# A change to a kernel

A Trainium2 kernel in Tile. Each change is traced through the code before it is run; then its result is given, and at the end why.

## The inputs

From the reference program:

~~~python
kernel_name = 'mk_adj_preln_d2_adj_256_fd6e89'
def setup_inputs(seed: int = 0):
    np.random.seed(seed)
    _w = jnp.asarray
    def _rec_inputs():
        import jax
        import jax.numpy as jnp
        _gk = jax.random.key(seed)
        x = -0.0002928 + 1 * jax.random.normal(jax.random.fold_in(_gk, 1), (16, 1024, 256), jnp.float32)
        _a = jax.random.bernoulli(jax.random.fold_in(_gk, 2), 0.0078125, (1024, 1024))
        _a = jnp.logical_or(_a, jnp.swapaxes(_a, -1, -2))
        _a = jnp.logical_or(_a, jnp.eye(1024, dtype=bool))
        _af = _a.astype(jnp.float32)
        _af = _af * jax.random.uniform(jax.random.fold_in(_gk, 3), (1024, 1024), jnp.float32, 0.05, 5.06092)
        adj = _af
        return x, adj
    x, adj = _rec_inputs()
    def _L0_gnn_setup():
        import jax, jax.numpy as jnp
        import numpy as np
        HEADS = 4
        key = jax.random.key(seed)
        k1, k2, k3 = jax.random.split(key, 3)
        B, N, C = (16, 1024, 256)
        x = jax.random.normal(k1, (B, N, C), dtype=jnp.float32)
        para = jnp.ones((1, C, 32, 32), dtype=jnp.float32)
        adj = jax.random.normal(k2, (N, N), dtype=jnp.float32)
        kv_w = jax.random.normal(k3, (C, 2 * C), dtype=jnp.float32) * 0.02
        return {'x': x, 'para': para, 'adj': adj, 'kv_w': kv_w}
    _L0_gnn_all = _L0_gnn_setup()
    _L0_gnn_in = {k: v for k, v in _L0_gnn_all.items() if k in ('para', 'kv_w', )}
    del _L0_gnn_all
    def _L1_gnn_setup():
        import jax, jax.numpy as jnp
        import numpy as np
        EPS = 1e-05
        def _batchnorm(x, gamma, beta):
            mu = jnp.mean(x, axis=0)
            var = jnp.var(x, axis=0)
            return (x - mu) * jax.lax.rsqrt(var + EPS) * gamma + beta
        key = jax.random.key(seed)
        ks = jax.random.split(key, 4)
        b, n, d, h, o = (32, 2048, 256, 512, 256)
        features = jax.random.normal(ks[0], (b, n, d), dtype=jnp.float32)
        A = jax.random.uniform(ks[1], (n, n), dtype=jnp.float32)
        lim1 = float(np.sqrt(6.0 / (d + h)))
        W1 = jax.random.uniform(ks[2], (h, d), minval=-lim1, maxval=lim1, dtype=jnp.float32)
        b1 = jnp.zeros((h,), jnp.float32)
        lim2 = float(np.sqrt(6.0 / (h + o)))
        W2 = jax.random.uniform(ks[3], (o, h), minval=-lim2, maxval=lim2, dtype=jnp.float32)
        b2 = jnp.zeros((o,), jnp.float32)
        g1 = jnp.ones((h,), jnp.float32)
        be1 = jnp.zeros((h,), jnp.float32)
        g2 = jnp.ones((o,), jnp.float32)
        be2 = jnp.zeros((o,), jnp.float32)
        return {'features': features, 'A': A, 'W1': W1, 'b1': b1, 'g1': g1, 'be1': be1, 'W2': W2, 'b2': b2, 'g2': g2, 'be2': be2}
    _L1_gnn_all = _L1_gnn_setup()
    _L1_gnn_in = {k: v for k, v in _L1_gnn_all.items() if k in ('W1', 'b1', 'g1', 'be1', 'W2', 'b2', 'g2', 'be2', )}
    del _L1_gnn_all
    return {
        "x": x,
        "adj": adj,
        "L0_gnn_para": _L0_gnn_in["para"],
        "L0_gnn_kv_w": _L0_gnn_in["kv_w"],
        "L1_gnn_W1": _L1_gnn_in["W1"],
        "L1_gnn_b1": _L1_gnn_in["b1"],
        "L1_gnn_g1": _L1_gnn_in["g1"],
        "L1_gnn_be1": _L1_gnn_in["be1"],
        "L1_gnn_W2": _L1_gnn_in["W2"],
        "L1_gnn_b2": _L1_gnn_in["b2"],
        "L1_gnn_g2": _L1_gnn_in["g2"],
        "L1_gnn_be2": _L1_gnn_in["be2"],
    }
~~~

## The kernel

This version passes the check below. Parts that the changes do not touch are left out, as marked.

~~~python
import math
from contextlib import ExitStack
import concourse.bass as bass
import concourse.tile as tile
from concourse import mybir
from concourse.bass import ts
from concourse.masks import make_identity
from concourse._compat import with_exitstack
F32 = mybir.dt.float32
AF = mybir.ActivationFunctionType
ALU = mybir.AluOpType
AX = mybir.AxisListType
PSUM = bass.MemoryType.PSUM
DRAM = bass.MemoryType.DRAM
P = 128
# ... lines 16 to 33 left out
    W2: bass.AP,
    b2: bass.AP,
    g2: bass.AP,
    be2: bass.AP,
    out: bass.AP,
    flag: bass.AP,
):
    nc = tc.nc
    B, N, C = x.shape
    HD = C // HEADS
    F1 = W1.shape[0]
    NC = N // P
    CC = C // P
# ... lines 47 to 53 stand in the diff
    ps_s = ctx.enter_context(tc.tile_pool(name="fps_s", bufs=3, space=PSUM))
# ... lines 55 to 60 stand in the diff
    make_identity(nc, ident)
    ones = const.tile([P, 32], F32, tag="ones", name="f_ones")
    nc.vector.memset(ones, 1.0)
    mhalf = const.tile([P, NC], F32, tag="mhalf", name="f_mhalf")
    nc.vector.memset(mhalf, -0.5)
    def column(src, n, name):
        t = const.tile([P, n], F32, tag=name, name=f"f_{name}")
        nc.gpsimd.dma_start(t, src.rearrange("(f p) -> p f", p=P))
        return t
    b1_t, g1_t, be1_t = column(b1, FC, "b1"), column(g1, FC, "g1"), column(be1, FC, "be1")
    b2_t, g2_t, be2_t = column(b2, CC, "b2"), column(g2, CC, "g2"), column(be2, CC, "be2")
    lasting = ctx.enter_context(tc.tile_pool(name="flasting", bufs=1))
    LASTING = ["z"] * 6 + ["w2n", "w2T"]
    st1 = const.tile([P, FC, TT, 6], F32, tag="st1", name="f_st1")
    rec = const.tile([P, B, NC, HEADS], F32, tag="rec", name="f_rec")
    def batchnorm_affine(st, n, gamma, beta, name, offset=None):
# ... lines 77 to 80 left out
        nc.vector.tensor_scalar_add(var, mv[:, :, 1], EPS)
        rstd = const.tile([P, n], F32, tag=f"{name}_rstd", name=f"f_{name}_rstd")
        nc.gpsimd.tensor_tensor(rstd, var, mhalf[:, :n], ALU.pow)
        s = const.tile([P, n], F32, tag=f"{name}_s", name=f"f_{name}_s")
        nc.vector.tensor_mul(s, rstd, gamma)
        if offset is not None:
            nc.vector.tensor_add(mv[:, :, 0], mv[:, :, 0], offset)
        ms = const.tile([P, n], F32, tag=f"{name}_ms", name=f"f_{name}_ms")
        nc.vector.tensor_mul(ms, mv[:, :, 0], s)
        t = const.tile([P, n], F32, tag=f"{name}_t", name=f"f_{name}_t")
        nc.vector.tensor_sub(t, beta, ms)
        return s, t
    with ExitStack() as stage:
# ... lines 94 to 101 stand in the diff
            nc.sync.dma_start(xt, x[b].rearrange("(c p) d -> p c d", p=P))
            return xt
        xs = {0: load_x(0)}
        adj_t = []
        for c in range(NC):
            t = lasting.tile(
                [P, N], F32, tag=LASTING[c], name=f"f_adj_{c}", bufs=6 if c < 6 else 1
            )
            nc.sync.dma_start(t, adj[ts(c, P), :])
            adj_t.append(t)
        kvw_t = big.tile([P, CC, 2 * C], F32, tag="kvw", name="f_kvw")
        nc.sync.dma_start(kvw_t, kv_w.rearrange("(c p) d -> p c d", p=P))
        xs[1] = load_x(1)
        para_v = para.rearrange("o (c p) h w -> p (o c) (h w)", p=P)
        class Norm:
# ... lines 117 to 133 left out
            def relu(self, c0, c1):
                if c0 == 0:
# ... lines 136 to 138 left out
                    self.h = two.tile([P, NC, C], F32, tag="h", name=f"f_h_{self.name}")
                for c in range(c0, c1):
                    nc.scalar.activation(
                        self.h[:, c, :],
                        self.xt[:, c, :],
                        AF.Relu,
                        bias=self.shift[:, c : c + 1],
                        scale=self.rstd[:, c : c + 1],
                        accum_out=None if self.sums is None else self.sums[:, c : c + 1],
                    )
        norms, hs, sums_of, cols, rows, ws = {}, {}, {}, {}, {}, {}
        def prepare_start(b):
            sums_of[b] = small.tile([P, NC], F32, tag="sums", name=f"f_sums_{b}")
            norms[b] = Norm(xs[b], f"a{b}", sums_of[b])
            norms[b].stats(0, NC)
            norms[b].invert()
# ... lines 155 to 171 stand in the diff
                w, rows[b], AF.Tanh, bias=cols[b][:, c : c + 1], scale=0.5 / C
            )
            bits = w.bitcast(I32)
            nc.vector.tensor_scalar(bits, bits, 0x7FFFFFFF, None, ALU.bitwise_and)
            nc.vector.scalar_tensor_tensor(w, w, 1.0, adj_t[c], ALU.subtract, ALU.mult)
            ws[b, c] = w
        def turn_h(b, d):
            ps = ps_s.tile([P, NC, P], F32, tag="s", name=f"f_hps_{b}_{d}")
            for c in range(NC):
                nc.tensor.transpose(ps[:, c, :], hs[b][:, c, ts(d, P)], ident)
            t = w4.tile([P, N], F32, tag="w4", name=f"f_hT_{b}_{d}")
            nc.vector.tensor_copy(t, ps.rearrange("p c q -> p (c q)"))
            return t
        def graph(b, between):
            gps = [ps_s.tile([P, N], F32, tag="s", name=f"f_gps_{b}_{d}") for d in range(CC)]
            hT = [None, None]
            for c in range(NC):
                for step in between.get(c, ()):
                    step()
                w = ws.pop((b, c))
                for d in range(CC):
                    for g in range(NH):
# ... lines 194 to 202 left out
            for step in between.get(NC, ()):
                step()
            para_t = []
            for d in range(CC):
                t = w4.tile([P, N], F32, tag="w4", name=f"f_para_{b}_{d}")
                nc.sync.dma_start(t, para_v[:, d, :])
                para_t.append(t)
            kT = big.tile([P, CC, N], F32, tag="kT", name=f"f_kT_{b}")
            qT = big.tile([P, CC, N], F32, tag="qT", name=f"f_qT_{b}")
            v = big.tile([P, NC, C], F32, tag="v", name=f"f_v_{b}")
            for d in range(CC):
                ps = ps_s.tile([P, N], F32, tag="s", name=f"f_kps_{b}_{d}")
                for g in range(NH):
# ... lines 216 to 223 left out
                nc.scalar.copy(kT[:, d, :], ps)
                nc.vector.tensor_mul(qT[:, d, :], gps[d], para_t[d])
                nc.scalar.activation(qT[:, d, :], qT[:, d, :], AF.Relu, scale=-SCALE)
            for c4 in range(0, NC, 4):
                ps = ps_s.tile([P, 4, C], F32, tag="s", name=f"f_vps_{b}_{c4}")
                for i in range(4):
                    for e in range(CC):
                        nc.tensor.matmul(
                            ps[:, i, :],
                            hT[e][:, ts(c4 + i, P)],
                            kvw_t[:, e, C : 2 * C],
                            start=(e == 0),
                            stop=(e == CC - 1),
                        )
                nc.scalar.copy(v[:, c4 : c4 + 4, :], ps)
# ... lines 239 to 250 stand in the diff
                        nc.tensor.matmul(
                            ps[:, e, :],
                            kT[rows_e, pair, ts(m, P)],
                            qT[rows_e, pair, ts(g, 512)],
                            start=True,
                            stop=True,
                        )
                    p = pp.tile([P, 2, 512], F32, tag="p", name=f"f_p_{b}_{s}_{m}")
                    nc.scalar.activation(p, ps, AF.Exp)
                    p_of[s, m] = p
                    if m == 1:
                        acc = pp.tile(
                            [P, 2, 512], F32, tag="acc", name=f"f_acc_{b}_{s}", bufs=2
                        )
                        nc.vector.tensor_add(acc, p_of[s, 0], p)
# ... lines 266 to 277 stand in the diff
                            o_of[s][e * HD : (e + 1) * HD, :],
                            v[:, m, ts(2 * pair + e, HD)],
                            p[:, e, :],
# ... lines 281 to 290 stand in the diff
                def denominators():
                    ps = ps_t.tile([P, 512], F32, tag="t", name=f"f_sps_{b}_{g}")
                    for pair in range(HEADS // 2):
                        acc = acc_of.pop(2 * g + pair)
                        for e in range(2):
                            hd = 2 * pair + e
                            nc.tensor.matmul(
                                ps[32 * hd : 32 * hd + 32, :],
                                ones,
                                acc[:, e, :],
                                start=True,
                                stop=True,
                            )
                    t = half.tile([P, 512], F32, tag="half", name=f"f_sums_{b}_{g}")
                    nc.scalar.copy(t, ps)
                    kept["sums"] = t
                def invert():
                    ps = ps_t.tile([P, 4, P], F32, tag="t", name=f"f_stps_{b}_{g}")
                    for j in range(4):
                        nc.tensor.transpose(ps[:, j, :], kept["sums"][:, ts(j, P)], ident)
# ... lines 311 to 314 left out
                def add(j2):
                    c = 4 * g + j2
                    ps = ps_t.tile([P, 2, C], F32, tag="t", name=f"f_ops_{b}_{c}")
                    for j in range(2):
                        for pair in range(HEADS // 2):
                            nc.tensor.transpose(
                                ps[:, j, ts(pair, P)],
                                oT_of[2 * g + pair][:, ts(j2 + j, P)],
                                ident,
                            )
                    t = half.tile([P, 2 * HEADS, HD], F32, tag="half", name=f"f_att_{b}_{c}")
                    nc.vector.tensor_mul(
                        t,
                        ps.rearrange("p j (h d) -> p (j h) d", d=HD),
                        rec[:, b, c : c + 2, :]
                        .rearrange("p j h -> p (j h)")
                        .unsqueeze(2)
                        .to_broadcast([P, 2 * HEADS, HD]),
                    )
                    here = xt[:, c : c + 2, :].rearrange("p j c -> p (j c)")
# ... lines 335 to 351 stand in the diff
            return ahatT[:, KH * k : KH * (k + 1), ts(j, 512)]
        def third_tiles(b, k):
            return [
                pp.tile([P, 2, 512], F32, tag="p", name=f"f_t{k}_{b}_{i}") for i in range(KH // 2)
            ]
        def make_thirds(b):
            made = [third_tiles(b, k) for k in range(3)]
            for i in range(KH // 2):
                at = slice(2 * i, 2 * i + 2)
                b11, b12 = block(0, 0)[:, at, :], block(0, 1)[:, at, :]
                b21, b22 = block(1, 0)[:, at, :], block(1, 1)[:, at, :]
                nc.vector.tensor_sub(made[1][i], b22, b12)
# ... lines 364 to 376 left out
        def linear1(b, h1, thirds, between):
            def a(i, k):
                return h1[:, KH * k : KH * (k + 1), ts(i, P)]
            def pair_of_sums(n):
                return pp.tile([P, 2, KH, P], F32, tag="acc", name=f"f_hs{n}_{b}", bufs=2)
# ... lines 382 to 387 left out
            def product(ps, left, right):
                for m in range(KH):
                    nc.tensor.matmul(
                        ps,
                        left[:, m, :],
                        right(m),
                        start=(m == 0),
                        stop=(m == KH - 1),
                    )
            def new(n):
                return ps_s.tile([P, 512], F32, tag="s", name=f"f_aps{n}_{b}")
            def resident(k, j):
# ... lines 400 to 406 stand in the diff
            ]
            m1 = new(1)
            product(m1, a(0, 0), resident(0, 0))
            u1 = kept(1)
            nc.scalar.copy(u1, m1)
            m2 = new(2)
            product(m2, a(0, 1), resident(1, 0))
            nc.vector.tensor_add(agg[0][:, 0, :], u1, m2)
            m6 = new(6)
# ... lines 416 to 426 stand in the diff
            nc.vector.tensor_add(u2, u2, m5)
            m4 = new(4)
            product(m4, a(1, 1), third(2))
            nc.vector.tensor_sub(agg[0][:, 1, :], u3, m4)
# ... lines 431 to 437 stand in the diff
                ps = ps_s.tile([P, 2, 512], F32, tag="s", name=f"f_zps_{t}_{f2}")
                z = w4.tile([P, 2, 512], F32, tag="w4", name=f"f_z1_{t}_{f2}")
                for i in range(2):
                    f = f2 + i
                    for d in range(CC):
                        nc.tensor.matmul(
                            ps[:, i, :],
                            w1T[:, d, ts(f, P)],
                            aggT[:, d, :],
                            start=(d == 0),
                            stop=(d == CC - 1),
# ... lines 449 to 470 stand in the diff
            if b < B:
                xs[b] = load_x(b)
        ahatT = big.tile([P, NC, N], F32, tag="ahatT", name="f_ahatT")
        deg = small.tile([P, NC], F32, tag="deg", name="f_deg", bufs=1)
        rsum = small.tile([P, NC], F32, tag="rsum", name="f_rsum", bufs=1)
        diag = small.tile([P, NC], F32, tag="diag", name="f_diag", bufs=1)
        dinv = small.tile([P, NC], F32, tag="dinv", name="f_dinv", bufs=1)
        drow = []
        def turn_adj(i, copy):
            ps = ps_s.tile([P, NC, P], F32, tag="s", name=f"f_adjps_{i}")
            for m in range(NC):
                nc.tensor.transpose(ps[:, m, :], adj_t[i][:, ts(m, P)], ident)
            copy(ahatT[:, :, ts(i, P)], ps)
        def unused(name):
            return pp.tile([P, N], F32, tag="p", name=f"f_unused_{name}")
# ... lines 486 to 504 left out
        def roots_row():
            t = pp.tile([P, N], F32, tag="p", name="f_drow")
            ps = ps_s.tile([P, NC, P], F32, tag="s", name="f_drowps")
            for c in range(NC):
                nc.tensor.transpose(ps[:, c, :], dinv[:, c : c + 1].to_broadcast([P, P]), ident)
            nc.scalar.copy(t, ps.rearrange("p c q -> p (c q)"))
            drow.append(t)
# ... lines 512 to 521 left out
        with tc.manual_schedule(engines={ENG.PE, ENG.Activation, ENG.DVE, ENG.Pool}):
            prepare_start(0)
            for i in range(2):
                turn_adj(i, nc.scalar.copy)
            prepare_end(0)
            for i in range(2, 4):
                turn_adj(i, nc.vector.tensor_copy)
            prepare_row(0)
            weights(0, 0)
            for i in range(4, 6):
                turn_adj(i, nc.vector.tensor_copy)
            weights(0, 1)
            w1n = w4.tile([P, FC, C], F32, tag="w4", name="f_w1n")
            nc.sync.dma_start(w1n, W1.rearrange("(f p) d -> p f d", p=P))
            w1T = big.tile([P, CC, F1], F32, tag="w1T", name="f_w1T")
            def turn_w1():
                nc.scalar.copy(w1T.rearrange("p d f -> p (d f)"), turned(w1n, FC, CC, "w1"))
            qkv = graph(
                0,
                {
                    0: [lambda: weights(0, 2)],
                    1: [lambda: weights(0, 3), lambda: turn_adj(6, nc.scalar.copy)],
                    2: [turn_w1, lambda: weights(0, 4), lambda: prepare_start(1)],
                    3: [lambda: weights(0, 5), lambda: turn_adj(7, nc.scalar.copy)],
                    4: [lambda: weights(0, 6), lambda: prepare_end(1)],
                    5: [lambda: weights(0, 7)],
                    7: [lambda: prepare_row(1)],
                },
            )
            diagonal()
# ... lines 552 to 559 stand in the diff
                left = attention(b, *qkv, hooks)
                def more(c):
                    return lambda: weights(b + 1, c)
                norm = Norm(xs[b], f"b{b}")
                between = {
                    0: [more(4), left[0], lambda: norm.stats(0, 4)],
                    1: [more(5), left[1]],
                    2: [left[2], more(6)],
                    3: [left[3], more(7), lambda: norm.stats(4, NC), norm.invert],
                    6: [lambda: norm.relu(0, 4)],
                    7: [lambda: norm.relu(4, NC)],
                    8: [lambda: leave(b), lambda: arrive(b + 2)],
                }
                if b == 0:
                    for m in range(NC):
                        between.setdefault(m // 2, []).append(lambda m=m: row_sums(m))
                        between[m // 2].append(lambda m=m: column_sums(m))
                    between[4] = [roots]
                    between[5] = [roots_row]
                    for m in range(NC):
                        between[5 + m // 4].append(lambda m=m: scale_adj(m))
                if b + 1 < B:
                    if 0 < b < B - 2:
                        thirds = load_thirds(b)
                    qkv = graph(b + 1, between)
                    if b == 0:
                        thirds = make_thirds(b)
                if b + 2 < B:
                    linear1_all(
# ... lines 589 to 595 stand in the diff
                    kept_h = norm.h
                else:
                    w2T = lasting.tile([P, FC, C], F32, tag="w2T", name="f_w2T")
                    def first():
                        norm.stats(0, 4)
# ... lines 601 to 606 stand in the diff
                        nc.scalar.copy(
                            w2T.rearrange("p f c -> p (f c)"), turned(w2n, CC, FC, "w2")
                        )
                        norm.relu(0, NC)
# ... lines 611 to 618 stand in the diff
        xts = {}
        def load_x1(b):
            xts[b] = io.tile([P, NC, C], F32, tag="x1", name=f"f_x1t_{b}")
            nc.sync.dma_start(xts[b], x1_d[b].rearrange("(p i) d -> p i d", i=NC))
        st2 = big.tile([P, CC, TT, 6], F32, tag="st2", name="f_st2")
        with tc.manual_schedule(engines={ENG.PE, ENG.Activation, ENG.DVE, ENG.Pool, ENG.SP}):
            s1, t1 = batchnorm_affine(st1, FC, g1_t, be1_t, "bn1")
            z2 = big.tile([P, CC, B, NC, P], F32, tag="z2", name="f_z2")
            every = rec.rearrange("p b c h -> p (b c h)")
            bad = const.tile([P, 4], F32, tag="bad", name="f_bad")
            nc.vector.tensor_reduce(bad[:, 0:1], every, AX.X, ALU.max)
            nc.vector.tensor_reduce(bad[:, 1:2], every, AX.X, ALU.min)
# ... lines 631 to 636 left out
            for t in range(TT):
                zs = []
                for f2 in range(0, FC, 2):
                    z = lasting.tile([P, 2, 512], F32, tag="z", name=f"f_z_{t}_{f2}", bufs=6)
                    nc.sync.dma_start(z, z1_d[t][:, f2 : f2 + 2, :])
                    zs.append(z)
                for f in range(FC):
                    nc.scalar.activation(
# ... lines 645 to 647 left out
                        bias=t1[:, f : f + 1],
# ... lines 649 to 653 left out
                for c in range(CC):
                    for f in range(FC):
                        nc.tensor.matmul(
# ... lines 657 to 660 left out
                            stop=(f == FC - 1),
                        )
                for c in range(CC):
                    b, g = divmod(t, NH)
                    mine = z2[:, c, b, :, ts(g, P // NH)]
# ... lines 666 to 672 left out
            for b in range(B):
                xt = xts.pop(b)
                for c in range(CC):
                    mine = z2[:, c, b, :, :].rearrange("p i q -> p (i q)")
                    nc.scalar.activation(
                        mine,
                        mine,
                        AF.Identity,
                        bias=t2[:, c : c + 1],
# ... lines 682 to 694 left out
                if b + AHEAD < B:
# ... lines 696 to 713 left out
):
    args = (x, adj, para, kv_w, W1, b1, g1, be1, W2, b2, g2, be2, out)
    pool = ctx.enter_context(tc.tile_pool(name="flag", bufs=1))
# ... lines 717 to 737 left out
):
    nc = tc.nc
    B, N, C = x.shape
    HD = C // HEADS
    F1 = W1.shape[0]
    NC = N // P
    CC = C // P
    FC = F1 // P
    NH = N // 512
    TT = B * N // 512
    SCALE = (1.0 + 1e-06) / (math.sqrt(HD) + 1e-06)
    const = ctx.enter_context(tc.tile_pool(name="const", bufs=1))
    dram = ctx.enter_context(tc.tile_pool(name="dram", bufs=1, space=DRAM))
    ps_s = ctx.enter_context(tc.tile_pool(name="ps_s", bufs=2, space=PSUM))
    ps_t = ctx.enter_context(tc.tile_pool(name="ps_t", bufs=2, space=PSUM))
    ps_o = ctx.enter_context(tc.tile_pool(name="ps_o", bufs=2, space=PSUM))
    x1_d = [dram.tile([P, NC, C], F32, tag=f"x1_{b}", name=f"x1_{b}") for b in range(B)]
    z1_d = [dram.tile([P, FC, 512], F32, tag=f"z1_{t}", name=f"z1_{t}") for t in range(TT)]
# ... lines 756 to 765 left out
    b1_t, g1_t, be1_t = column(b1, FC, "b1"), column(g1, FC, "g1"), column(be1, FC, "be1")
    b2_t, g2_t, be2_t = column(b2, CC, "b2"), column(g2, CC, "g2"), column(be2, CC, "be2")
    st1 = const.tile([P, FC, TT, 6], F32, tag="st1", name="st1")
# ... lines 769 to 783 left out
    with ExitStack() as stage:
        big = stage.enter_context(tc.tile_pool(name="big", bufs=1))
        two = stage.enter_context(tc.tile_pool(name="two", bufs=2))
        w4 = stage.enter_context(tc.tile_pool(name="w4", bufs=3))
        pp = stage.enter_context(tc.tile_pool(name="pp", bufs=8))
        ptp = stage.enter_context(tc.tile_pool(name="ptp", bufs=3))
        small = stage.enter_context(tc.tile_pool(name="small", bufs=3))
        def load_x(b):
            xt = two.tile([P, NC, C], F32, tag="x", name=f"x_{b}")
# ... lines 793 to 795 left out
        adj_t = big.tile([P, NC, N], F32, tag="adj", name="adj_t")
# ... lines 797 to 800 left out
        para_t = big.tile([P, CC, N], F32, tag="para", name="para_t")
        nc.sync.dma_start(para_t, para.rearrange("o (c p) h w -> p (o c) (h w)", p=P))
        w1n = w4.tile([P, FC, C], F32, tag="w4", name="w1n")
        nc.sync.dma_start(w1n, W1.rearrange("(f p) d -> p f d", p=P))
        w1T = big.tile([P, CC, F1], F32, tag="w1T", name="w1T")
        for d in range(CC):
            ps = ps_t.tile([P, FC, P], F32, tag="t", name=f"w1ps_{d}")
            for f in range(FC):
                nc.tensor.transpose(ps[:, f, :], w1n[:, f, ts(d, P)], ident)
            nc.vector.tensor_copy(w1T[:, d, :], ps.rearrange("p f q -> p (f q)"))
        def layernorm_relu(xt, name, sums=None):
# ... lines 812 to 823 left out
            h = two.tile([P, NC, C], F32, tag="h", name=f"h_{name}")
            for c in range(NC):
                nc.scalar.activation(
# ... lines 827 to 829 left out
                    bias=shift[:, c : c + 1],
                    scale=rstd[:, c : c + 1],
                    accum_out=None if sums is None else sums[:, c : c + 1],
                )
            return h
        def prepare(b, xt):
# ... lines 836 to 839 left out
            hT = big.tile([P, CC, N], F32, tag="hT", name=f"hT_{b}")
            for d in range(CC):
                for g in range(NH):
# ... lines 843 to 846 left out
            row = big.tile([P, N], F32, tag="row", name=f"row_{b}")
            for g in range(NH):
# ... lines 849 to 853 left out
                nc.scalar.copy(row[:, ts(g, 512)], ps)
            return h, hT, row, col
        def graph(b, h, hT, row, col):
            gps = [ps_s.tile([P, N], F32, tag="s", name=f"gps_{b}_{d}") for d in range(CC)]
            for c in range(NC):
                w = w4.tile([P, N], F32, tag="w4", name=f"w_{b}_{c}")
                nc.scalar.activation(w, row, AF.Tanh, bias=col[:, c : c + 1], scale=0.5 / C)
# ... lines 861 to 864 left out
                for d in range(CC):
                    for g in range(NH):
# ... lines 867 to 873 left out
            kT = big.tile([P, CC, N], F32, tag="kT", name=f"kT_{b}")
            for d in range(CC):
                for g in range(NH):
# ... lines 877 to 885 left out
                    nc.scalar.copy(kT[:, d, ts(g, 512)], ps)
            qT = big.tile([P, CC, N], F32, tag="qT", name=f"qT_{b}")
# ... lines 888 to 891 left out
            for c in range(0, NC, 2):
# ... lines 893 to 902 left out
                nc.scalar.copy(v[:, c : c + 2, :], ps)
            return qT, kT, v
        def scores(b, pair, quarter, j, qT, kT, group):
            c = 2 * quarter + j
            for e in range(2):
                rows = slice(e * HD, (e + 1) * HD)
                s = ps_s.tile([P, N], F32, tag="s", name=f"s_{b}_{pair}_{c}_{e}")
                for g in range(NH):
                    nc.tensor.matmul(
                        s[:, ts(g, 512)],
                        qT[rows, pair, ts(c, P)],
                        kT[rows, pair, ts(g, 512)],
                        start=True,
                        stop=True,
                    )
                i = 2 * j + e
                nc.vector.tensor_reduce(
                    group["nmax"][:, i : i + 1], s, AX.X, ALU.max, negate=True
                )
                p = pp.tile([P, N], F32, tag="p", name=f"p_{b}_{pair}_{c}_{e}")
                nc.scalar.activation(
                    p,
                    s,
                    AF.Exp,
                    bias=group["nmax"][:, i : i + 1],
                    accum_out=group["sums"][:, i : i + 1],
                )
                group["p"][i] = p
        def turn(group, m):
# ... lines 932 to 938 left out
            if m % 2:
                nc.scalar.copy(to, of)
# ... lines 941 to 943 left out
        def values(group, v, ms):
            b, pair, quarter = group["id"]
            if group["o"] is None:
                group["o"] = ps_o.tile([P, 2 * P], F32, tag="o", name=f"o_{b}_{pair}_{quarter}")
                group["pt"] = turn(group, 0)
            for m in ms:
                pt = group["pt"]
                if m + 1 < NC:
                    group["pt"] = turn(group, m + 1)
                for e in range(2):
                    nc.tensor.matmul(
                        group["o"][e * HD : (e + 1) * HD, :],
                        v[:, m, ts(2 * pair + e, HD)],
                        pt[:, e, :],
                        start=(m == 0),
                        stop=(m == NC - 1),
                    )
        def add_to_x(group, xt):
            b, pair, quarter = group["id"]
            oT = ptp.tile([P, 2 * P], F32, tag="oT", name=f"oT_{b}_{pair}_{quarter}", bufs=2)
            nc.scalar.copy(oT, group["o"])
            rec = small.tile([P, 4], F32, tag="rec", name=f"rec_{b}_{pair}_{quarter}")
            nc.vector.reciprocal(rec, group["sums"])
            ps = ps_o.tile([P, 2, P], F32, tag="o", name=f"ops_{b}_{pair}_{quarter}")
            for j in range(2):
                nc.tensor.transpose(ps[:, j, :], oT[:, ts(j, P)], ident)
# ... lines 970 to 980 left out
        def linear1(b, h1):
            for g in range(NH):
                aggT = w4.tile([P, CC, 512], F32, tag="w4", name=f"aggT_{b}_{g}")
                for d in range(CC):
                    ps = ps_t.tile([P, 512], F32, tag="t", name=f"aps_{b}_{g}_{d}")
                    for m in range(NC):
                        nc.tensor.matmul(
                            ps,
                            h1[:, m, ts(d, P)],
                            ahatT[:, m, ts(g, 512)],
                            start=(m == 0),
                            stop=(m == NC - 1),
                        )
                    nc.vector.tensor_copy(aggT[:, d, :], ps)
                t = NH * b + g
                for f2 in range(0, FC, 2):
                    z = w4.tile([P, 2, 512], F32, tag="w4", name=f"z1_{t}_{f2}")
                    for i in range(2):
                        f = f2 + i
                        ps = ps_t.tile([P, 512], F32, tag="t", name=f"zps_{t}_{f}")
                        for d in range(CC):
                            nc.tensor.matmul(
                                ps,
                                w1T[:, d, ts(f, P)],
                                aggT[:, d, :],
                                start=(d == 0),
                                stop=(d == CC - 1),
                            )
                        nc.scalar.activation(z[:, i, :], ps, AF.Identity, bias=b1_t[:, f : f + 1])
                        nc.vector.bn_stats(st1[:, f, t, :], z[:, i, :])
                    nc.gpsimd.dma_start(z1_d[t][:, f2 : f2 + 2, :], z)
        ready = prepare(0, x_next)
        ahatT = big.tile([P, NC, N], F32, tag="ahatT", name="ahatT")
# ... lines 1014 to 1016 left out
        for m in range(NC):
            for g in range(NH):
# ... lines 1019 to 1026 left out
            on = small.tile([P, P], F32, tag="on", name=f"on_{m}", bufs=1)
# ... lines 1028 to 1033 left out
        drow = w4.tile([P, N], F32, tag="w4", name="drow")
        for g in range(NH):
# ... lines 1036 to 1038 left out
                on = small.tile([P, P], F32, tag="on", name=f"on2_{c}", bufs=1)
# ... lines 1040 to 1046 left out
        h1 = None
        for b in range(B):
            xt = x_next
            if b + 1 < B:
                x_next = load_x(b + 1)
            qT, kT, v = graph(b, *ready)
            if h1 is not None:
                linear1(b - 1, h1)
            before = None
            todo = [(pair, quarter) for pair in range(HEADS // 2) for quarter in range(NC // 2)]
            for n, (pair, quarter) in enumerate(todo):
# ... lines 1058 to 1065 left out
                for j in range(2):
                    scores(b, pair, quarter, j, qT, kT, group)
                    if before is not None:
                        values(before, v, range(j * NC // 2, (j + 1) * NC // 2))
                if before is not None:
                    add_to_x(before, xt)
                before = group
                if n == len(todo) // 2 and b + 1 < B:
                    ready = prepare(b + 1, x_next)
            values(before, v, range(NC))
            add_to_x(before, xt)
            nc.gpsimd.dma_start(x1_d[b], xt)
            h1 = layernorm_relu(xt, f"b{b}")
        linear1(B - 1, h1)
    with ExitStack() as stage:
        big = stage.enter_context(tc.tile_pool(name="big2", bufs=1))
        io = stage.enter_context(tc.tile_pool(name="io", bufs=3))
        w2n = big.tile([P, CC, F1], F32, tag="w2n", name="w2n")
        nc.sync.dma_start(w2n, W2.rearrange("(c p) f -> p c f", p=P))
        w2T = big.tile([P, FC, C], F32, tag="w2T", name="w2T")
        for f2 in range(0, FC, 2):
            ps = ps_t.tile([P, 2, CC, P], F32, tag="t", name=f"w2ps_{f2}")
            for i in range(2):
                for c in range(CC):
                    nc.tensor.transpose(ps[:, i, c, :], w2n[:, c, ts(f2 + i, P)], ident)
            nc.vector.tensor_copy(
                w2T[:, f2 : f2 + 2, :].rearrange("p f c -> p (f c)"),
# ... lines 1093 to 1095 left out
        s1, t1 = batchnorm_affine(st1, FC, g1_t, be1_t, "bn1")
        z2 = big.tile([P, CC, TT, 512], F32, tag="z2", name="z2")
        for t in range(TT):
            z = io.tile([P, FC, 512], F32, tag="z", name=f"z_{t}")
            nc.sync.dma_start(z, z1_d[t])
            for f in range(FC):
                nc.scalar.activation(
                    z[:, f, :], z[:, f, :], AF.Relu, bias=t1[:, f : f + 1], scale=s1[:, f : f + 1]
                )
            for c in range(CC):
                ps = ps_t.tile([P, 512], F32, tag="t", name=f"z2ps_{t}_{c}")
                for f in range(FC):
                    nc.tensor.matmul(
                        ps, w2T[:, f, ts(c, P)], z[:, f, :], start=(f == 0), stop=(f == FC - 1)
# ... lines 1110 to 1113 left out
        for t in range(TT):
            b, g = divmod(t, NH)
            xt = io.tile([P, 4, C], F32, tag="x1", name=f"x1t_{t}")
            nc.sync.dma_start(xt, x1_d[b][:, 4 * g : 4 * g + 4, :])
            for c in range(CC):
                nc.scalar.activation(
                    z2[:, c, t, :],
                    z2[:, c, t, :],
                    AF.Identity,
                    bias=t2[:, c : c + 1],
# ... lines 1124 to 1138 left out
def kernel(**inputs):
# ... lines 1140 to 1146 left out
    for name in _INS:
        a = _np.ascontiguousarray(inputs[name])
        arrays[f"in_{name}_dram"] = a
        args.append(nc.dram_tensor(f"in_{name}_dram", a.shape, _mybir.dt.from_np(a.dtype), kind="ExternalInput").ap())
    for i, (shape, dtype) in enumerate(_OUTS):
        dt = _mybir.dt.from_np(_np.dtype(dtype))
        args.append(nc.dram_tensor(f"out_{i}_dram", shape, dt, kind="ExternalOutput").ap())
# ... lines 1154 to 1158 left out
~~~

## The check

Each version is built for the chip and then run in the instruction-level simulator with its race detector on. The run must end, and the outputs must be finite and agree with the reference within bounds. A version can fail by a data race, a semaphore race, a deadlock, NaN or inf, wrong values, a read of memory that it has not written, or a refusal by the build. The simulator fills memory that was never written with NaN and refuses most reads of bytes that still belong to an earlier tile. Tile gives a tile its slot at its first write; tiles of one tag take their slots in the order in which the code first writes them, while other ready work may be reordered; a deadlock over slots is found when the kernel is built.

## Change 1, to the kernel above

~~~diff
--- before.py
+++ after.py
@@ -47,7 +47,6 @@
     FC = F1 // P
     NH = N // 512
     TT = B * N // 512
-    G = 4
     SCALE = (1.0 + 1e-06) / (math.sqrt(HD) + 1e-06)
     const = ctx.enter_context(tc.tile_pool(name="fconst", bufs=1))
     dram = ctx.enter_context(tc.tile_pool(name="fdram", bufs=1, space=DRAM))
@@ -55,6 +54,7 @@
     ps_o = ctx.enter_context(tc.tile_pool(name="fps_o", bufs=1, space=PSUM))
     ps_t = ctx.enter_context(tc.tile_pool(name="fps_t", bufs=1, space=PSUM))
     x1_d = [dram.tile([N, C], F32, tag=f"fx1_{b}", name=f"fx1_{b}") for b in range(B)]
+    row_d = [dram.tile([N], F32, tag=f"frow_{b}", name=f"frow_{b}") for b in range(B)]
     t_d = [dram.tile([P, 4, 512], F32, tag=f"ft_{k}", name=f"ft_{k}") for k in range(3)]
     z1_d = [dram.tile([P, FC, 512], F32, tag=f"fz1_{t}", name=f"fz1_{t}") for t in range(TT)]
     ident = const.tile([P, P], F32, tag="ident", name="f_ident")
@@ -94,8 +94,8 @@
         big = stage.enter_context(tc.tile_pool(name="fbig", bufs=1))
         two = stage.enter_context(tc.tile_pool(name="ftwo", bufs=2))
         w4 = stage.enter_context(tc.tile_pool(name="fw4", bufs=5))
-        pp = stage.enter_context(tc.tile_pool(name="fpp", bufs=7))
-        half = stage.enter_context(tc.tile_pool(name="fhalf", bufs=5))
+        pp = stage.enter_context(tc.tile_pool(name="fpp", bufs=NC))
+        half = stage.enter_context(tc.tile_pool(name="fhalf", bufs=4))
         small = stage.enter_context(tc.tile_pool(name="fsmall", bufs=2))
         def load_x(b):
             xt = two.tile([P, NC, C], F32, tag="x", name=f"f_x_{b}")
@@ -155,17 +155,21 @@
         def prepare_end(b):
             norms[b].relu(0, NC)
             hs[b] = norms.pop(b).h
+        def prepare_row(b):
             cols[b] = small.tile([P, NC], F32, tag="col", name=f"f_col_{b}")
             nc.vector.tensor_scalar_mul(cols[b], sums_of[b], -0.5 / C)
-        def prepare_row(b):
             row = big.tile([P, N], F32, tag="row", name=f"f_row_{b}")
+            rows[b] = row
+            if b > 1:
+                nc.sync.dma_start(row_d[b].rearrange("(c p) -> p c", p=P), sums_of[b])
+                nc.sync.dma_start(row, row_d[b].unsqueeze(0).to_broadcast([P, N]))
+                return
             ps = ps_s.tile([P, NC, P], F32, tag="s", name=f"f_rps_{b}")
             for c in range(NC):
                 nc.tensor.transpose(
                     ps[:, c, :], sums_of[b][:, c : c + 1].to_broadcast([P, P]), ident
                 )
             nc.scalar.copy(row, ps.rearrange("p c q -> p (c q)"))
-            rows[b] = row
         def weights(b, c):
             w = w4.tile([P, N], F32, tag="w4", name=f"f_w_{b}_{c}")
             nc.scalar.activation(
@@ -239,12 +243,10 @@
             return qT, kT, v
         def attention(b, qT, kT, v, hooks):
             steps = [(g, pair) for g in range(NH) for pair in range(HEADS // 2)]
-            groups = [(s, m0) for s in range(len(steps)) for m0 in range(0, NC, G)]
             p_of, acc_of, oT_of, o_of = {}, {}, {}, {}
-            def scores(i):
-                s, m0 = groups[i]
+            def scores(s):
                 g, pair = steps[s]
-                for m in range(m0, m0 + G):
+                for m in range(NC):
                     ps = ps_s.tile([P, 2, 512], F32, tag="s", name=f"f_s_{b}_{s}_{m}")
                     for e in range(2):
                         rows_e = slice(e * HD, (e + 1) * HD)
@@ -266,12 +268,10 @@
                         acc_of[s] = acc
                     elif m > 1:
                         nc.vector.tensor_add(acc_of[s], acc_of[s], p)
-            def values(i):
-                s, m0 = groups[i]
+            def values(s):
                 g, pair = steps[s]
-                if m0 == 0:
-                    o_of[s] = ps_o.tile([P, 512], F32, tag="o", name=f"f_o_{b}_{s}")
-                for m in range(m0, m0 + G):
+                o_of[s] = ps_o.tile([P, 512], F32, tag="o", name=f"f_o_{b}_{s}")
+                for m in range(NC):
                     p = p_of.pop((s, m))
                     for e in range(2):
                         nc.tensor.matmul(
@@ -281,10 +281,9 @@
                             start=(m == 0),
                             stop=(m == NC - 1),
                         )
-                if m0 + G == NC:
-                    oT = half.tile([P, 512], F32, tag="half", name=f"f_oT_{b}_{s}")
-                    nc.scalar.copy(oT, o_of.pop(s))
-                    oT_of[s] = oT
+                oT = half.tile([P, 512], F32, tag="half", name=f"f_oT_{b}_{s}")
+                nc.scalar.copy(oT, o_of.pop(s))
+                oT_of[s] = oT
             def finish(g):
                 xt = xs[b]
                 kept = {}
@@ -335,17 +334,15 @@
                     nc.vector.tensor_add(here, here, t.rearrange("p h d -> p (h d)"))
                 return [denominators, invert, lambda: add(0), lambda: add(2)]
             first = finish(0)
-            for i in range(len(groups)):
+            for i in range(len(steps)):
                 scores(i)
                 for step in hooks.get(i, ()):
                     step()
-                if i >= 5:
-                    first[i - 4]()
-                if i > 0:
-                    values(i - 1)
-                if i == 4:
-                    first[0]()
-            values(len(groups) - 1)
+                if i >= 2:
+                    first[2 * i - 3]()
+                values(i)
+                if i in (1, 2):
+                    first[2 * i - 2]()
             return finish(1)
         KH = NC // 2
         def block(k, j):
@@ -400,7 +397,10 @@
                 return lambda m: block(k, j)[:, m, :]
             def third(k):
                 return lambda m: thirds[k][m // 2][:, m % 2, :]
+            spare = two.tile([P, 4, 512], F32, tag="x", name="f_u") if b + 2 == B else None
             def kept(n):
+                if spare is not None:
+                    return spare[:, n, :]
                 return half.tile([P, 512], F32, tag="half", name=f"f_u{n}_{b}")
             agg = [
                 w4.tile([P, CC, 512], F32, tag="w4", name=f"f_aggT_{b}_{g}") for g in range(NH)
@@ -416,11 +416,12 @@
             product(m6, s2, third(0))
             u2 = kept(2)
             nc.vector.tensor_add(u2, u1, m6)
-            between[0](agg[0])
+            between[0]()
             m7 = new(7)
             product(m7, s3, third(1))
             u3 = kept(3)
             nc.vector.tensor_add(u3, u2, m7)
+            between[1]()
             m5 = new(5)
             product(m5, s1, resident(0, 1))
             nc.vector.tensor_add(agg[1][:, 1, :], u3, m5)
@@ -431,7 +432,7 @@
             m3 = new(3)
             product(m3, s4, resident(1, 1))
             nc.vector.tensor_add(agg[1][:, 0, :], u2, m3)
-            between[1](agg[1])
+            between[2](agg)
         def linear1_out(b, g, aggT):
             t = NH * b + g
             for f2 in range(0, FC, 2):
@@ -449,22 +450,21 @@
                         )
                 for i in range(2):
                     f = f2 + i
-                    nc.scalar.activation(
-                        z[:, i, :], ps[:, i, :], AF.Identity, bias=b1_t[:, f : f + 1]
-                    )
+                    if g + 1 == NH and f2 + 2 == FC:
+                        nc.vector.tensor_scalar_add(z[:, i, :], ps[:, i, :], b1_t[:, f : f + 1])
+                    else:
+                        nc.scalar.activation(
+                            z[:, i, :], ps[:, i, :], AF.Identity, bias=b1_t[:, f : f + 1]
+                        )
                 for i in range(2):
                     nc.vector.bn_stats(st1[:, f2 + i, t, :], z[:, i, :])
                 nc.sync.dma_start(z1_d[t][:, f2 : f2 + 2, :], z)
-        def linear1_all(b, h1, thirds, after_first=lambda: None, after_second=lambda: None):
-            kept = {}
-            def first(aggT):
-                kept["agg"] = aggT
-                after_first()
-            def second(aggT):
-                linear1_out(b, 0, kept["agg"])
-                after_second()
-                linear1_out(b, 1, aggT)
-            linear1(b, h1, thirds, [first, second])
+        def linear1_all(b, h1, thirds, early, late, last):
+            def second(agg):
+                linear1_out(b, 0, agg[0])
+                last()
+                linear1_out(b, 1, agg[1])
+            linear1(b, h1, thirds, [early, late, second])
         def leave(b):
             nc.sync.dma_start(x1_d[b].rearrange("(c p) d -> p c d", p=P), xs[b])
         def arrive(b):
@@ -552,8 +552,8 @@
             for b in range(B):
                 hooks = {}
                 if b + 1 < B:
-                    at = (0, 1, 2, 4) if b else (2, 3, 4, 6)
-                    hooks = {at[c]: [lambda c=c: weights(b + 1, c)] for c in range(4)}
+                    for c in range(4):
+                        hooks.setdefault(c // 2, []).append(lambda c=c: weights(b + 1, c))
                 else:
                     w2n = lasting.tile([P, CC, F1], F32, tag="w2n", name="f_w2n")
                     nc.sync.dma_start(w2n, W2.rearrange("(c p) f -> p c f", p=P))
@@ -589,7 +589,8 @@
                         b,
                         norm.h,
                         thirds,
-                        lambda: (prepare_start(b + 2), prepare_end(b + 2)),
+                        lambda: prepare_start(b + 2),
+                        lambda: prepare_end(b + 2),
                         lambda: prepare_row(b + 2),
                     )
                 elif b + 1 < B:
@@ -601,6 +602,7 @@
                         left[1]()
                     def second():
                         left[2]()
+                    def third():
                         left[3]()
                         norm.stats(4, NC)
                         norm.invert()
@@ -611,8 +613,10 @@
                         leave(b)
                     left[0]()
                     thirds = load_thirds(b)
-                    linear1_all(b - 1, kept_h, thirds, first, second)
-                    linear1_all(b, norm.h, thirds)
+                    def nothing():
+                        pass
+                    linear1_all(b - 1, kept_h, thirds, first, second, third)
+                    linear1_all(b, norm.h, thirds, nothing, nothing, nothing)
     with ExitStack() as stage:
         big = stage.enter_context(tc.tile_pool(name="fbig2", bufs=1))
         io = stage.enter_context(tc.tile_pool(name="fio", bufs=AHEAD))
~~~

### Trace

1. Hunks in order.
- `G = 4` is removed.
- `row_d`: 16 DRAM tiles `[1024]` fp32 are added.
- `pp` bufs go 7 → 8 (tag "p", 4 KiB each); `half` bufs go 5 → 4 (2 KiB each).
- `cols[b]` moves into `prepare_row`; for b > 1 `row` comes from two `nc.sync` DMAs through `row_d[b]`.
- `scores(s)` and `values(s)` run all 8 chunks of a step; "p" holds 8 tiles; `ps_o` "o" gets one tile per step.
- The attention loop has 4 trips, with `first[...]` re-indexed.
- `spare`, tag "x", `[P, 4, 512]`, replaces the "half" tiles of `kept` when `b + 2 == B`.
- `linear1` takes three hooks.
- The last two bias adds of `linear1_out`, in its g = 1 call only, move to VectorE, reading PSUM.
- `linear1_all` gets `early, late, last`.
- Weight hooks sit at trips 0, 0, 1, 1.
- `second` is split into `second` and `third` for the last batch.

2. Constants: B = 16, NC = 8, CC = 2, NH = 2, KH = 4. FC = 512/128 = 4. HEADS = 4 follows from the four 32-partition groups of `denominators`, so HD = 64. SBUF grows by 4 KiB for "p" and shrinks by 2 KiB for "half": +2 KiB per partition. `spare` is 8 KiB, equal to an "x" tile `[P, 8, 256]`. The total cannot be formed, as `Norm` and the prologue are partly left out.

3. Tag "p", 8 slots, order per engine fixed by `manual_schedule`. `scores(s)` writes 8 tiles; TensorE runs `values(s)` before `scores(s+1)`, so the Exp of (s+1, 0) finds a slot once `values(s)` and VectorE's `tensor_add` into `acc` have read p(s, 0). The thirds are 3 × 2 = 6 tiles, dead after `linear1`. For b = 0, `drow` plus `unused` tiles precede `make_thirds`; one more slot only relaxes that. Eight live against eight slots fits.

4. Finish order. i=0: scores, hooks, values. i=1: values(1), `first[0]` (denominators, pops acc 0 and 1). i=2: `first[1]` (invert), values(2), `first[2]` (add(0)). i=3: `first[3]` (add(2)), values(3). Tag "acc" has 2 slots: acc2 is written in scores(2), after TensorE ran denominators at the end of i=1. All four steps run once, in dependency order.

5. Tag "half", 4 slots, inside attention. oT0, oT1, sums0: 3 live. i=2: invert reads sums0 last; oT2 makes 3; att(0) makes 4, and dies at its `tensor_add`. i=3: att(2) makes 4 with oT0, oT1, oT2; then oT0, oT1 and att die, and oT3 fits. `left`: oT2, oT3, sums1, later att: peak 3. Does `invert` take a "half" tile in lines 311 to 314? Those lines are left out; with one more the count at i=2 would be oT0, oT1, sums0 plus one, still 4.

6. "half" in `linear1`. For b ≤ 13, `left` has finished inside `graph`; u1, u2, u3 are 3 tiles. For the last batch, `linear1_all(14, kept_h, ...)` runs with oT2, oT3 and sums1 of batch 15 live, which is where `spare` applies (14 + 2 == 16). `kept(1..3)` index `spare[:, 1..3, :]`, inside dim 4, each written before it is read (`nc.scalar.copy(u1, m1)`, `tensor_add(u2, u1, m6)`, `tensor_add(u3, u2, m7)`); slice 0 is never touched. Is an "x" slot free? `leave(14)` runs at `between[8]` of `graph(15)`, `arrive(16)` loads nothing, so xs[14] is released and xs[15] and `spare` share the 2 slots. `linear1_all(15)` has 17 ≠ 16 and uses three "half" tiles after `left[3]`.

7. Hooks for the last batch: `first` after m6, `second` (add(0)) after m7, `third` (add(2), stats, invert, w2T, relu, leave) between the two `linear1_out` calls. `norm.relu` takes one of the 2 "h" slots; `kept_h` was last read by the sums and products of `linear1`, before `third`. `first` runs `norm.stats(0, 4)` on chunks finished within attention. The `pair_of_sums` "acc" tiles follow `left[0]()`, which frees acc2 and acc3.

8. Tag "w4", 5 slots. Entering attention(b): agg1 and the z tiles of `linear1(b-1)` die independently of attention. weights 0 to 3 take four slots at trips 0, 0, 1, 1, as many as before the change held by the end of attention. For b = 0 the para tiles die in `graph(0)` and w1n at `turn_w1`. Moving the allocations earlier adds no cycle: ScalarE's Tanh waits only on z stores on the SP queue.

9. `cols`. `weights(0, 0)` follows `prepare_row(0)`; `prepare_row(1)` is `between[7]` of `graph(0)`, before the hooks of attention(0). `prepare_row(b+2)` runs in `linear1(b)`, before attention(b+1) calls `weights(b+2, c)`. "col" has 2 slots, and cols[b+1] is last read in `graph(b+1)`. Each column is written before its first read.

10. The DRAM round trip. `nc.sync.dma_start(row_d[b].rearrange("(c p) -> p c", p=P), sums_of[b])` writes element c·128 + p from `sums[p, c]`, all 1024 elements once. The old transposes gave `row[q, c·128 + p] = sums[p, c]`, the same layout. The second DMA reads what the first wrote. The Trainium skill, "DMA: Bandwidth & Descriptors", warns that a shared queue gives no order; here `row_d[b]` is a pool tile, so Tile places the completion wait, as for `z1_d`. `sums_of[b]` is written by `accum_out` in `prepare_end`, now `late`, before `last`.

11. Are the two access patterns legal? The destination view is `[128, 8]` with steps 1 and 128: a strided last dim. The same skill page states that this lowers to one descriptor per element: 1024 over 16 engines, 64 each, far below 65,535. The `column` helper already uses `"(f p) -> p f"` views, but on `nc.gpsimd` and as a source; this one is a destination on the SP queue. Whether the builder accepts it there, the Trainium skill does not say. The broadcast source has step 0 with 128 outermost, and that page allows a repeating source; no cast is involved.

12. SP queue cycle? The `row` load waits for the single "row" slot, last read by `weights(b+1, 7)` in `graph(b+1)`, already past. The z stores of `linear1_out(b, 1)` behind it are only delayed.

13. `tensor_scalar_add(z[:, i, :], ps[:, i, :], b1_t[:, f : f + 1])`: one PSUM tensor input, an fp32 pointer scalar in SBUF at partition 0, SBUF output. Each `ps[:, i, :]` is its own bank, and only VectorE reads this tile. Its neighbour `bn_stats` reads z on the same engine under Tile's dependency. The sum is the same value as before.

14. Weighing. Slot counts for "p", "half", "x", "h" and "w4" close, several exactly at the limit, and no read precedes its write. The open risks are a build refusal: the element-strided SP store of step 11, or the +2 KiB of step 2. Neither follows from the printed lines. The riskiest new access is the broadcast read of `row_d[b]`, closed by the preceding `dma_start(row_d[b].rearrange(...), sums_of[b])` on the same tracked tile. The version is expected to pass.

Verdict before the run: it passes the check (chance of passing: 62 in 100).

### Result

The version passed the check. It also gave the right result on a Trainium2 chip.

## Why change 1 passed

A near version deadlocked:

~~~text
DeadlockException: Deadlock detected!
Tile f_z_3_0_10775 (needed by I-10776, InstDMACopy from kernel.py::642) is waiting for a slot of tag 'z' of pool 'flasting' (bufs=6); all of that tag's slots are held by f_z_0_0_10712, f_z_0_2_10714, f_z_1_0_10733, f_z_1_2_10735, f_z_2_0_10754, f_z_2_2_10756.
Tile f_att_15_4_10468 (needed by I-10469, InstTensorTensor from kernel.py::325) is waiting for a slot of tag 'half' of pool 'fhalf' (bufs=4); all of that tag's slots are held by f_oT_15_2_10304, f_oT_15_3_10387, f_u2_14_10440, f_u3_14_10461.
[cut]
~~~

From that version to this one:

~~~diff
--- before.py
+++ after.py
@@ -398,5 +398,8 @@
             def third(k):
                 return lambda m: thirds[k][m // 2][:, m % 2, :]
+            spare = two.tile([P, 4, 512], F32, tag="x", name="f_u") if b + 2 == B else None
             def kept(n):
+                if spare is not None:
+                    return spare[:, n, :]
                 return half.tile([P, 512], F32, tag="half", name=f"f_u{n}_{b}")
             agg = [
~~~

The tightest place is tag "half" after its cut from 5 to 4 slots, in the last batch. There `linear1_all(b - 1, kept_h, thirds, first, second, third)` runs batch 14's `linear1` while oT2 and oT3 of batch 15 are live. The deciding rule comes from the code and the check's slot rule: a tile gets a slot at its first write, and with a fixed engine order it hangs if every holder's last reader has to wait, in its engine's order or through its data, for that blocked write.

Without `spare`, sums1 and u1 are released before u3 is written, leaving the four holders the message names: `f_oT_15_2`, `f_oT_15_3`, `f_u2_14`, `f_u3_14`. `between[1]()` follows `nc.vector.tensor_add(u3, u2, m7)` and runs `left[2]`, add(0) with c = 4, whose `f_att_15_4` needs a fifth slot. u2 and u3 are still read by VectorE adds after m5, m4 and m3, behind the blocked `tensor_mul`; both oT tiles wait for add(2) in `third`. The "z" wait is likely downstream of this. The build finds the cycle, so no program results.

`spare = two.tile([P, 4, 512], F32, tag="x", name="f_u") if b + 2 == B else None` moves u1 to u3 into the "x" slot freed after `leave(14)`. During batch 14's `linear1`, "half" then peaks at 3: oT2, oT3 and sums1 or att.

The trace in hindsight. Step 6 decided it: it saw that batch 14's `linear1` overlaps live "half" tiles of batch 15 and that `spare` takes the "x" slot freed after `leave(14)`. It did not count the five tiles the near version needed against four slots. One clause is false: step 8 says that ScalarE's Tanh waits only on z stores, but it also reads `rows[b]` and `cols[b]`, and a z tile's slot also waits for its `bn_stats`. None of these waits closed a cycle.

Step 5 rested on left-out lines of `invert`; step 2's HEADS = 4 was read around a gap. The result settles both open doubts: the build accepted the element-strided SP store into `row_d[b]` and the extra 2 KiB per partition, and the chip run gave the right values through that round trip.

To carry over. When a change cuts a tag's bufs or moves a hook, count the live tiles of that tag at each hook point in engine order, above all in the tail iteration where two batches' work is interleaved, and check that some holder's last reader precedes the new tile's first write.
